# A change to a kernel

A Trainium2 kernel in raw Bass. Each change is traced through the code before it is run; then its result is given, and at the end why.

## The inputs

From the reference program:

~~~python
kernel_name = 'mk_gps_d4_gnn_r16_1f8160'
~~~

The reference program's inputs, by name, type and shape:

~~~text
x: float32 [3125, 256]
src: int32 [50000]
dst: int32 [50000]
edge_weight: float32 [50000]
L0_gnn_W: float32 [256, 256]
L0_gnn_att_src: float32 [4, 64]
L0_gnn_att_dst: float32 [4, 64]
L0_gnn_bias: float32 [256]
L0_gnn_gamma: float32 [256]
L0_gnn_beta: float32 [256]
L0_mix_w_qkv: float32 [256, 768]
L0_mix_b_qkv: float32 [768]
L0_mix_kln_g: float32 [32]
L0_mix_kln_b: float32 [32]
L0_mix_vln_g: float32 [32]
L0_mix_vln_b: float32 [32]
L0_mix_w1: float32 [256, 256]
L0_mix_b1: float32 [256]
L0_mix_w2: float32 [256, 256]
L0_mix_b2: float32 [256]
L0_ffn_gate_w: float32 [256, 8]
L0_ffn_gate_b: float32 [8]
L0_ffn_W1: float32 [8, 256, 512]
L0_ffn_b1: float32 [8, 512]
L0_ffn_W2: float32 [8, 512, 256]
L0_ffn_b2: float32 [8, 256]
L1_gnn_c1_w1: float32 [256, 256]
L1_gnn_c1_b1: float32 [256]
L1_gnn_c1_w2: float32 [256, 256]
L1_gnn_c1_b2: float32 [256]
L1_gnn_c1_g: float32 [256]
L1_gnn_c1_b: float32 [256]
L1_gnn_bn1_g: float32 [256]
L1_gnn_bn1_b: float32 [256]
L1_gnn_c2_w1: float32 [256, 256]
L1_gnn_c2_b1: float32 [256]
L1_gnn_c2_w2: float32 [256, 256]
L1_gnn_c2_b2: float32 [256]
L1_gnn_c2_g: float32 [256]
L1_gnn_c2_b: float32 [256]
L1_gnn_bn2_g: float32 [256]
L1_gnn_bn2_b: float32 [256]
L1_mix_W_qkv: float32 [256, 384]
L1_mix_W_out: float32 [128, 256]
L1_mix_b_out: float32 [256]
L1_ffn_Wg: float32 [256, 8]
L1_ffn_bg: float32 [8]
L1_ffn_bias: float32 [8]
L1_ffn_W1: float32 [8, 256, 512]
L1_ffn_b1: float32 [8, 512]
L1_ffn_W2: float32 [8, 512, 256]
L1_ffn_b2: float32 [8, 256]
L2_gnn_W: float32 [256, 256]
L2_gnn_att_src: float32 [8, 32]
L2_gnn_att_dst: float32 [8, 32]
L2_gnn_bias: float32 [256]
L2_gnn_gamma: float32 [256]
L2_gnn_beta: float32 [256]
L2_mix_W_qkv: float32 [256, 768]
L2_mix_b_qkv: float32 [768]
L2_mix_W_out: float32 [256, 256]
L2_mix_b_out: float32 [256]
L2_ffn_attention_mask: float32 [8, 1, 1, 256]
L2_ffn_wr: float32 [256, 1]
L2_ffn_br: float32 [1]
L2_ffn_w1: float32 [256, 1024]
L2_ffn_b1: float32 [1024]
L2_ffn_w2: float32 [1024, 256]
L2_ffn_b2: float32 [256]
L3_gnn_W1: float32 [256, 512]
L3_gnn_b1: float32 [512]
L3_gnn_W2: float32 [512, 512]
L3_gnn_b2: float32 [512]
L3_gnn_W3: float32 [512, 256]
L3_gnn_b3: float32 [256]
L3_mix_wq: float32 [256, 256]
L3_mix_wk: float32 [256, 256]
L3_mix_wv: float32 [256, 256]
L3_mix_wo: float32 [256, 256]
L3_mix_bo: float32 [256]
L3_mix_ln_k_g: float32 [64]
L3_mix_ln_k_b: float32 [64]
L3_mix_ln_v_g: float32 [64]
L3_mix_ln_v_b: float32 [64]
L3_ffn_Wr: float32 [256, 8]
L3_ffn_br: float32 [8]
L3_ffn_ln_g: float32 [8, 256]
L3_ffn_ln_b: float32 [8, 256]
L3_ffn_W1: float32 [8, 256, 1024]
L3_ffn_b1: float32 [8, 1024]
L3_ffn_W2: float32 [8, 1024, 256]
L3_ffn_b2: float32 [8, 256]
~~~

## The kernel

This version passes the check below. Parts that the changes do not touch are left out, as marked.

~~~python
import numpy as np
import concourse.bass as bass
from concourse import mybir
from contextlib import ExitStack
F32 = mybir.dt.float32
BF16 = mybir.dt.bfloat16
U16 = mybir.dt.uint16
I32 = mybir.dt.int32
ALU = mybir.AluOpType
ACT = mybir.ActivationFunctionType
AX = mybir.AxisListType.X
N, D, E = 3125, 256, 50000
P, T = 125, 25
CH = [(c * 500, 500) for c in range(4)] + [(2000 + c * 375, 375) for c in range(3)]
BIG = 1e30
# ... lines 16 to 26 left out
    def put(self, name, *key, by=1):
        v = self.value[name] = self.value.get(name, 0) + by
        assert v < 32000, name
        if key:
            self.steps[key] = (name, v)
        return self.sem(name), by
    def land(self, name, *key):
        return self.put(name, *key, by=16)
    def of(self, *key):
        name, v = self.steps.get(key, ("none", 1))
        return self.sem(name), v
# ... lines 38 to 50 left out
        before, self.held[i], self.where[key] = self.held[i], key, i
        return self.aps[i], before
    def of(self, *key):
        return self.aps[self.where.get(key, 0)]
# ... lines 55 to 62 left out
def bcast(v, n, k=1):
    s = list(v.shape)
    return v.unsqueeze(k).broadcast_to(s[:k] + [n] + s[k:])
def rows(v, n):
    return v.rearrange("(t p) f -> p t f", p=n)
def program(nc, inp, out):
    ctx = ExitStack()
    book = Book(lambda name: ctx.enter_context(nc.semaphore(name)))
    put, land, of, last = book.put, book.land, book.of, book.last
    arena = ctx.enter_context(nc.sbuf_tensor("arena", [128, WORDS], F32))
    banks = Banks([ctx.enter_context(nc.psum_tensor(f"bank{i}", [128, 512], F32)) for i in range(8)])
    def at(off, *dims, p=P, dt=F32):
        n = int(np.prod(dims))
        words = n if dt in (F32, I32) else (n + 1) // 2
        assert off + words <= WORDS, (off, words)
        v = arena[0:p, off:off + words]
        if dt != F32:
            v = v.bitcast(dt)
            v = v[:, 0:n]
        if len(dims) == 2:
            v = v.rearrange("p (a b) -> p a b", a=dims[0])
        elif len(dims) == 3:
            v = v.rearrange("p (a b c) -> p a b c", a=dims[0], b=dims[1])
        return v
    def dd(name, shape, dt=F32):
        return nc.dram_tensor(name, shape, dt, kind="Internal").ap()
    def vec_n(name):
        src = inp[name] if len(inp[name].shape) == 1 else inp[name].rearrange("a b -> (a b)")
        return src.partition_broadcast(P)
    def mat(src):
        return src.rearrange("(k p) f -> p k f", p=128)
    def vec_t(sp, dst, src):
        return sp.dma_start(dst, src.rearrange("(k p) -> p k", p=128), allow_slow_non_contiguous=True)
# ... lines 96 to 168 left out
    def norm_tiles_dve(e, g, src, dst, by=None, between=None):
        for i, (t0, t1) in enumerate(HALVES):
            for t in range(t0, t1):
                if by:
                    e.wait_ge(*of(*by(t)))
                ins = e.bn_stats(st6[:, t, :], src[:, t, :])
# ... lines 175 to 188 left out
            for t in range(t0, t1):
                if t % 2 == 0:
                    e.tensor_scalar(dst[:, t, :], src[:, t, :], mv[:, t, 0:1], rs[:, t:t + 1], ALU.subtract,
                                    ALU.mult).then_inc(*put("norm_v", g, "tile", t))
    def norm_tiles_act(e, g, src, dst, between=None):
        for i, (t0, t1) in enumerate(HALVES):
# ... lines 195 to 199 left out
            for t in range(t0, t1):
                if t % 2:
                    e.activation(dst[:, t, :], src[:, t, :], ACT.Identity, bias=rs2[:, t:t + 1],
                                 scale=rs[:, t:t + 1]).then_inc(*put("norm_s", g, "tile", t))
    def turn_pe(e, g, src, ready, gate=None):
        for c, (n0, w) in enumerate(CH):
            for kk in range(2):
# ... lines 207 to 209 left out
                for i in range(w // P):
# ... lines 211 to 213 left out
                    ins = e.transpose(ps[:, i * P:(i + 1) * P], src[:, t, kk * 128:(kk + 1) * 128], ident[0:P, 0:P])
# ... lines 215 to 328 left out
        for ps, before in pair:
# ... lines 330 to 672 left out
        ps, before = banks.take(g, "ctx", **HIGH)
# ... lines 674 to 784 left out
    def l2_mix_sp(e):
        e.dma_start(m2W, mat(inp["L2_mix_W_qkv"])).then_inc(*land("mix_w"))
        e.dma_start(m2b, inp["L2_mix_b_qkv"][0:512].partition_broadcast(P)).then_inc(*land("mix_w"))
        e.dma_start(m2bv, inp["L2_mix_b_qkv"][512:768].partition_broadcast(128)).then_inc(*land("mix_w"))
# ... lines 789 to 1041 left out
    class Moe:
        def __init__(self, g, pre, hid, fn, kind, gate_w, biases, affine=False, last=False):
# ... lines 1044 to 1066 left out
            self.cnt, self.tl, self.st, self.CM = at(o, 8), at(o + 8, 8), at(o + 16, 8), at(o + 24, 8, T)
            o += 224
            self.sl, self.shi, self.slo, self.wi = (at(o + i * 50, 2, T) for i in range(4))
# ... lines 1070 to 1090 left out
    def moe_sp(e, m):
# ... lines 1092 to 1105 left out
        def weights(k):
# ... lines 1107 to 1114 left out
            e.dma_start(m.b2[i], inp[m.pre + "_b2"][bass.ds(v, 1), :].rearrange("o f -> (o f)").partition_broadcast(128)
# ... lines 1116 to 1163 left out
        ps, before = banks.take(g, "rows_")
# ... lines 1165 to 1230 left out
    def moe_top2(e, m, V):
        src = V
        for r in range(2):
            dst, top = ((m.sel, m.m1), (m.o1, m.x1))[r]
            settle(e, e.tensor_reduce(top, src, AX, ALU.max), "moe_v")
            settle(e, e.tensor_tensor(m.eq, src, bcast(top, 8, 2), ALU.is_equal), "moe_v")
            settle(e, e.tensor_tensor(m.eq, m.eq, bcast(iota8, T), ALU.mult), "moe_v")
            settle(e, e.tensor_reduce(m.x1, m.eq, AX, ALU.max), "moe_v")
            settle(e, e.tensor_tensor(dst, m.eq, bcast(m.x1, 8, 2), ALU.is_equal), "moe_v")
            if r == 0:
                settle(e, e.scalar_tensor_tensor(out=m.V2, in0=m.sel, scalar=-3e38, in1=V, op0=ALU.mult, op1=ALU.add),
                       "moe_v")
                src = m.V2
        settle(e, e.tensor_tensor(m.V2, m.sel, m.o1, ALU.add), "moe_v", m.g, "picked")
    def moe_dve(e, m):
# ... lines 1246 to 1283 left out
        settle(e, e.memset(m.st[:, 0:1], 0.0), "moe_v")
        for i in range(1, 8):
            settle(e, e.tensor_tensor(m.st[:, i:i + 1], m.st[:, i - 1:i], m.tl[:, i - 1:i], ALU.add), "moe_v")
        for i in range(1, 8):
            settle(e, e.scalar_tensor_tensor(out=m.ei, in0=kj, scalar=m.st[:, i:i + 1], in1=m.ei, op0=ALU.is_ge,
# ... lines 1289 to 1291 left out
        settle(e, e.scalar_tensor_tensor(out=m.R, in0=bcast(m.st, T), scalar=float(SLOTS), in1=m.R, op0=ALU.mult,
                                         op1=ALU.add), "moe_v")
        for i, pick in enumerate((m.sel, m.o1)):
            for v, dst in ((m.R, m.sl), (m.cw, m.wi)):
                settle(e, e.tensor_tensor(m.TM, pick, v, ALU.mult), "moe_v")
                settle(e, e.tensor_reduce(dst[:, i, :], m.TM, AX, ALU.add), "moe_v")
        settle(e, e.tensor_scalar(m.shi, m.sl, 1.0 / 128, -127.0 / 256, ALU.mult, ALU.add), "moe_v")
        settle(e, e.tensor_scalar(m.shi, m.shi, MAGIC, None, ALU.add), "moe_v")
        settle(e, e.tensor_scalar(m.shi, m.shi, MAGIC, None, ALU.subtract), "moe_v")
        settle(e, e.scalar_tensor_tensor(out=m.slo, in0=m.shi, scalar=-128.0, in1=m.sl, op0=ALU.mult, op1=ALU.add), "moe_v")
        shi, slo, wi = (v.rearrange("p i t -> p (i t)") for v in (m.shi, m.slo, m.wi))
        e.wait_ge(*of(g, "table"))
        e.tensor_tensor(m.lo1, bcast(iota128[0:P, :], 2 * T), bcast(slo, 128, 2), ALU.is_equal).then_inc(*put("moe_v"))
        e.tensor_tensor(m.hi1, bcast(iota128[0:P, 0:64], 2 * T), bcast(shi, 64, 2), ALU.is_equal).then_inc(*put("moe_v"))
# ... lines 1306 to 1383 left out
    def l2_ffn_sp(e):
# ... lines 1385 to 1387 left out
        e.dma_start(f2row, row_of(0, 0, N).partition_broadcast(P)).then_inc(*land("row", "f2", "row"))
# ... lines 1389 to 1391 left out
        ps, before = banks.take(g, "wT")
# ... lines 1393 to 1426 left out
    def l2_ffn_dve(e):
# ... lines 1428 to 1437 left out
        for ci, (n0, w) in enumerate(CH):
            t0, t1 = n0 // P, (n0 + w) // P
            for t in range(t0, t1):
# ... lines 1441 to 1449 left out
                e.scalar_tensor_tensor(out=f2jk[:, lo:hi], in0=f2row[:, lo:hi], scalar=sc, in1=tri, op0=ALU.is_equal,
# ... lines 1451 to 1466 left out
    ROWS = KC // 4
# ... lines 1468 to 1475 left out
    iotaL, iotaP = at(Q0 + 4347, P, p=128), at(Q0 + 4472, 1, p=128)
# ... lines 1477 to 1502 left out
    def prep_pool(e):
        e.iota(iotaL.bitcast(I32), pattern=[[1, P]], base=0, channel_multiplier=0).then_inc(*put("prep_g"))
        e.iota(iotaP.bitcast(I32), pattern=[[1, 1]], base=0, channel_multiplier=1).then_inc(*put("prep_g"))
# ... lines 1506 to 1526 left out
    def edges_sp(e):
        e.dma_start(pDI, inp["dst"].rearrange("(p b) -> p b", b=NB)).then_inc(*land("edges", "p", "targets"))
        e.dma_start(pSI, inp["src"].rearrange("(p b) -> p b", b=NB)).then_inc(*land("edges"))
# ... lines 1530 to 1532 left out
    def prep_sp(e):
# ... lines 1534 to 1542 left out
        for i in range(NB // PB):
# ... lines 1544 to 1547 left out
            e.dma_start(pLR, LROW[i * PB:(i + 1) * PB, :].partition_broadcast(P)).then_inc(*land("prep_b"))
            e.dma_start(pZ[i % 2][P:P + 2], LIFT[0:2, i * PB:(i + 1) * PB, :]).then_inc(*land("prep_b"))
            e.dma_start(pX[i % 2][P + 1:P + 3, :, 2 * T:], LIFT[1:3, i * PB:(i + 1) * PB, :]).then_inc(
                *land("prep_b", "p", "piece", i))
        e.wait_ge(*of("x"))
    def prep_pe(e):
        e.wait_ge(*of("p", "tl"))
        for i, src in enumerate((pL, pCT, pNS)):
# ... lines 1556 to 1560 left out
            for q in range(4):
                ins = e.transpose(ps[0:100, q * 125:(q + 1) * 125], src[:, q * 100:(q + 1) * 100], ident[0:P, 0:P])
            ins.then_inc(*put("prep_p", "p", "rowmm", i))
        e.wait_ge(*of("p", "st"))
        for c in range(NB // 20):
# ... lines 1566 to 1568 left out
            e.wait_ge(*of("p", "sl", c))
# ... lines 1570 to 1620 left out
    def prep_dve(e):
        for v in (iotaL, iotaP):
# ... lines 1623 to 1636 left out
        for c, src in ((5, pDI), (2, pW), (0, pSI)):
            ins = e.tensor_copy(VAL[0:P, :, c], src)
# ... lines 1639 to 1651 left out
        e.tensor_tensor(pST, bcast(iotaL[0:P, 0:T], NB), bcast(pT, T, 2), ALU.is_equal).then_inc(*put("prep_v", "p", "st"))
        for c in range(NB // 20):
# ... lines 1654 to 1657 left out
            e.tensor_tensor(pSL[c % 2], bcast(iotaL[0:P, :], 20), bcast(pL[:, c * 20:(c + 1) * 20], P, 2),
                            ALU.is_equal).then_inc(*put("prep_v", "p", "sl", c))
        e.wait_ge(*of("p", "hist", NB // 20 - 1))
        settle(e, e.tensor_reduce(ncnt, pHB[:, :, 1:NB + 1], AX, ALU.add), "prep_v", "p", "count")
        e.tensor_scalar(nempty, ncnt, 0.0, None, ALU.is_equal).then_inc(*put("prep_v"))
# ... lines 1663 to 1678 left out
        def onehots(i, step):
            if i < NB // PB:
                x = pX[i % 2]
                if step == 0:
                    e.wait_ge(*of("p", "piece", i))
                    if i > 1:
                        e.wait_ge(*of("p", "pairsmm", 20 * i - 21))
                    e.tensor_scalar(x[0:P, :, 2 * T:], pLR, iotaP[0:P, :], None, ALU.is_equal).then_inc(*put("prep_v"))
                elif step == 1:
                    e.tensor_scalar(pZ[i % 2][0:P], pLR, iotaP[0:P, :], None, ALU.is_equal).then_inc(
# ... lines 1689 to 1732 left out
        settle(e, e.tensor_scalar(eTK, etid[0:T, :], iotaP[0:T, :], None, ALU.is_equal), "prep_v", "p", "tiles")
# ... lines 1734 to 1758 left out
    def order_pe(e):
# ... lines 1760 to 1768 left out
        for i, (key, src) in enumerate((("first", rPREV), ("neb", rNEXT))):
# ... lines 1770 to 1773 left out
            for g in range(4):
                ins = e.transpose(ps[:, g * ROWS:(g + 1) * ROWS], src[:, g * 128:(g + 1) * 128], ident[0:ROWS, 0:ROWS])
            ins.then_inc(*put("order_p", "o", key + "mm"))
        ps, before = banks.take("o", "rb")
# ... lines 1778 to 1785 left out
        ps, before = banks.take("o", "ends2")
# ... lines 1787 to 1796 left out
    def order_dve(e):
# ... lines 1798 to 1810 left out
        e.tensor_scalar(sRf, rPREV, -BIG, None, ALU.mult).then_inc(*put("order_v"))
# ... lines 1812 to 1816 left out
        settle(e, e.tensor_scalar(sRb, banks.of("o", "rb")[0:ROWS, :], -BIG, None, ALU.mult), "order_v", "o", "rb")
        for i, src in enumerate((sRf, sRb)):
            e.tensor_copy(rB[2 * i], src[:, 0:1].broadcast_to([ROWS, 8])).then_inc(*put("order_v"))
            settle(e, e.tensor_reduce(rB[2 * i + 1][:, 0:1], src, AX, ALU.min), "order_v")
            settle(e, e.tensor_copy(rB[2 * i + 1][:, 1:8], rB[2 * i + 1][:, 0:1].broadcast_to([ROWS, 7])), "order_v", "o",
                   "ends")
        e.memset(sRf[:, 0:1], -BIG).then_inc(*put("order_v"))
        e.memset(sRb[:, 0:1], -BIG).then_inc(*put("order_v"))
# ... lines 1825 to 1858 left out
                e.wait_ge(*of(*before))
            e.wait_ge(*of(m.g, "onehot", k))
            if m.heads:
                e.wait_ge(*of(m.g, "extra", k))
                e.wait_ge(*of(m.g, "weighed", k))
            else:
                e.wait_ge(*of(m.g, "rows", k))
            e.matmul(ps[0:P, 0:m.full], m.S[k % SRING], m.G[k % RING], start=True, stop=True).then_inc(
                *put("pass_p", m.g, "summed", k))
        upto(9 * KC)
    def pass_act(e, m, steps=None):
        upto = beside(steps)
        for k in range(KC):
            upto(k)
            if k >= RING:
                e.wait_ge(*of(m.g, "summed", k - RING))
            e.activation(m.G[k % RING][:, m.width:m.full], m.extra[:, k, :], ACT.Copy).then_inc(
                *put("pass_s", m.g, "extra", k))
        upto(9 * KC)
    def pass_dve(e, m, steps=None):
        upto = beside(steps)
        offs = []
        def onehot(k):
            if k < KC:
                if k >= SRING:
                    e.wait_ge(*of(m.g, "summed", k - SRING))
                if m.weight is None:
                    ins = e.tensor_scalar(m.S[k % SRING], iotaL, edl[:, k:k + 1], None, ALU.is_equal)
                else:
                    ins = e.tensor_scalar(m.S[k % SRING], iotaL, edl[:, k:k + 1], m.weight[:, k:k + 1], ALU.is_equal,
                                          ALU.mult)
                ins.then_inc(*put("pass_v", m.g, "onehot", k))
        def weigh(k):
            c = m.width // m.heads
            v = m.G[k % RING][:, 0:m.width].rearrange("p (h c) -> p h c", c=c)
            e.wait_ge(*of(m.g, "rows", k))
            e.tensor_tensor(v, v, bcast(m.factor[:, k, :], c, 2), ALU.mult).then_inc(*put("pass_v", m.g, "weighed", k))
        def add(k):
            if k % 16 == 0:
                offs[:] = [0] * 16 if e is count else nc.values_load_multi_w_load_instructions(
                    etidi[0:1, k:k + 16], engines=(mybir.EngineType.DVE,), min_val=0, max_val=(T - 1) * m.full,
                    skip_runtime_bounds_check_because="a tile's number, 0 to 24, times the width of a tile")[1]
            o = arena[0:P, bass.ds(offs[k % 16] + m.acc0, m.full)]
            e.wait_ge(*of(m.g, "summed", k))
            if k:
                e.wait_ge(*of(m.g, "added", k - 1))
            e.tensor_tensor(o, banks.of(m.g, "added", k)[0:P, 0:m.full], o, ALU.add).then_inc(*put("pass_v", m.g, "added", k))
        e.wait_ge(*last("pass_v"))
        onehot(0)
        onehot(1)
        lag = 2 if m.heads else 1
        for k in range(KC + lag):
            upto(k)
            onehot(k + 2)
            if m.heads and k < KC:
                weigh(k)
            if k >= lag:
                add(k - lag)
        upto(9 * KC)
        e.wait_ge(*last("pass_v"))
    class Gat:
        def __init__(self, g, pre, H, C, eps, ng, w0):
            self.g, self.pre, self.H, self.C, self.eps, self.looks = g, pre, H, C, eps, KC // 16 - ng
            self.table, self.terms = dd("TAB" + g, [N, H * (C + 1)]), dd("TERM" + g, [N, H])
            o = S0 + 6250
            self.h1 = at(o, T, H, C + 1)
            o += 6600
            self.asN, self.adN, self.slN, self.tmp = (at(o + i * 200, H, T) for i in range(4))
            self.hi, self.mid, self.lo = ([at(o + 800 + 100 * (3 * i + j), H, T, dt=BF16) for i in range(3)]
                                          for j in range(3))
            self.sl2 = at(o + 1700, H, T)
            o += 1900
            self.W = at(w0, 2, D + 2 * H, p=128)
            self.att = [at(w0 + 600 + 256 * i, D, p=128) for i in range(2)]
            self.Wa = at(w0 + 1200, 2, D, p=128)
            self.bi, self.ga, self.be = (at(o + 256 * i, D) for i in range(3))
            self.asT = at(o, T, H)
            self.asad = at(S0 + 12850, 2, 200)[:, :, 0:H * T].rearrange("p a (h t) -> p a h t", t=T)
            o += 1024
            assert o <= 28600
# ... lines 1939 to 1950 stand in the diff
                self.order += full[0:2] + half[0:1]
                full, half = full[2:], half[1:]
            self.as_ = at(XN0, KC, H, p=128)
            self.ds_ = at(S0 + 6250, KC, 2 * H, p=128)
            self.F = [at(B + 4096 * i, H, 512, p=ROWS) for i in range(2)]
            self.back = at(S0 + 6250, H, KC, p=128)
            self.ends = [at(B + 8192 + 8 * i, H, p=ROWS) for i in range(4)]
            self.endT = [at(B + 8232 + ROWS * i, ROWS, p=H) for i in range(4)]
            self.ex, self.fm = at(38500, KC, H, p=128), at(41828, KC, H, p=128)
            assert 41828 + KC * H <= Q0
            self.run = Pass(g, self.table, H * (C + 1), B, 6400, factor=self.ex, extra=self.fm)
# ... lines 1962 to 1968 stand in the diff
            e.dma_start(v, inp[a.pre + name].rearrange("a b -> (a b)").partition_broadcast(128)).then_inc(
                *land("gat_w", a.g, "loads"))
    def source_sp(e, a):
        e.wait_ge(*of(a.g, "ones"))
        for t0 in range(0, T, 5):
            e.wait_ge(*of(a.g, "out", t0 + 4))
            e.wait_ge(*of(a.g, "out", t0 + 3))
            e.dma_start(rows(a.table, P)[:, t0:t0 + 5, :], a.h1[:, t0:t0 + 5].rearrange("p t h c -> p t (h c)")).then_inc(
                *land("gat_t", a.g, "table"))
        e.wait_ge(*of(a.g, "term"))
        e.dma_start(rows(a.terms, P), a.asT).then_inc(*land("gat_u", a.g, "terms"))
    def source_pe(e, a):
        e.wait_ge(*of(a.g, "weights"))
        lin_n_pe(e, a.g, XT, 2, a.W, D + 2 * a.H, range(T))
    def source_act(e, a):
        for t in range(1, T, 2):
            e.wait_ge(*of(a.g, "mm", t))
            ps = banks.of(a.g, "out", t)[0:P, :]
            e.activation(a.h1[:, t, :, 0:a.C], ps[:, 0:D].rearrange("p (h c) -> p h c", c=a.C), ACT.Copy).then_inc(
                *put("gat_s"))
            e.activation(a.asad[:, :, :, t], ps[:, D:D + 2 * a.H].rearrange("p (a h) -> p a h", a=2), ACT.Copy).then_inc(
                *put("gat_s", a.g, "out", t))
    def source_weights_dve(e, a):
        e.wait_ge(*of(a.g, "loads"))
        for i, att in enumerate(a.att):
            settle(e, e.tensor_tensor(a.Wa, a.W[:, :, 0:D], bcast(att, 2), ALU.mult), "gat_v")
            settle(e, e.tensor_reduce(a.W[:, :, D + i * a.H:D + (i + 1) * a.H],
                                      a.Wa.rearrange("p k (h c) -> p k h c", c=a.C), AX, ALU.add), "gat_v", a.g, "weights")
    def source_dve(e, a):
        e.memset(a.h1[:, :, :, a.C], 1.0).then_inc(*put("gat_v", a.g, "ones"))
        for t in range(0, T, 2):
            e.wait_ge(*of(a.g, "mm", t))
            ps = banks.of(a.g, "out", t)[0:P, :]
            e.tensor_copy(a.h1[:, t, :, 0:a.C], ps[:, 0:D].rearrange("p (h c) -> p h c", c=a.C)).then_inc(*put("gat_v"))
            e.tensor_copy(a.asad[:, :, :, t], ps[:, D:D + 2 * a.H].rearrange("p (a h) -> p a h", a=2)).then_inc(
                *put("gat_v", a.g, "out", t))
        e.wait_ge(*of(a.g, "out", T - 2))
        e.wait_ge(*last("gat_v"))
        e.tensor_copy(a.asT, a.asN.rearrange("p h t -> p t h")).then_inc(*put("gat_v", a.g, "term"))
        settle(e, e.tensor_tensor(a.slN, a.asN, a.adN, ALU.add), "gat_v")
        settle(e, e.scalar_tensor_tensor(out=a.slN, in0=a.slN, scalar=0.2, in1=a.slN, op0=ALU.mult, op1=ALU.max), "gat_v")
    def logits_pool(e, a):
        e.wait_ge(*of(a.g, "terms"))
        for k in range(16 * a.looks, KC):
            if k > 16 * a.looks + 7:
                e.wait_ge(*of(a.g, "term", k - 8))
            e.indirect_dma_start(out=a.as_[:, k, :], out_offset=None, in_=a.terms[:, :],
                                 in_offset=bass.IndirectOffsetOnAxis(ap=eidx[:, k:k + 1], axis=0)).then_inc(
                *land("logit_g%d" % (k % 8), a.g, "term", k))
    def logits_sp(e, a):
        for n, i in enumerate(a.order):
            if n > 2:
                e.wait_ge(*of(a.g, "looked", a.order[n - 3]))
            if n == 2:
                e.wait_ge(*of(a.g, "terms"))
                for x in (1, 2):
                    e.wait_ge(*of(a.g, "adx", 6 * a.H - x))
# ... lines 2026 to 2033 stand in the diff
        n = 0
        for q in range(6 * H // 6):
            ps, before = banks.take(a.g, "dt", q)
            if before:
                e.wait_ge(*of(*before))
            tb = ps[:, :].bitcast(BF16)
            for u in range(6):
                j, s = (6 * q + u) // 3, u % 3
                src = (a.hi, a.mid, a.lo)[s][1 + j // H][:, j % H, :]
                ins = e.transpose(tb[0:T, u * 128:u * 128 + P], src, pIDB2[:, 0:P])
            ins.then_inc(*put("logit_p", a.g, "dtmm", q))
        e.wait_ge(*of(a.g, "dt", H - 1))
        for n in range(6 * H):
            ps, before = banks.take(a.g, "adx", n)
            if before:
                e.wait_ge(*of(*before))
            if n % 6 == 0:
                e.wait_ge(*of(a.g, "dt", n // 6))
            e.matmul(ps[0:P, 0:KC], a.dt[:, n, :], eTK, start=True, stop=True).then_inc(*put("logit_p", a.g, "adxmm", n))
        e.wait_ge(*of(a.g, "adx", 6 * H - 1))
        e.wait_ge(*of(a.g, "adx", 6 * H - 2))
    def logits_pe(e, a):
# ... lines 2056 to 2062 stand in the diff
                if before:
                    e.wait_ge(*of(*before))
                for j in range(per):
                    k = c * per + j
                    o = ps[:, j * HT:(j + 1) * HT]
                    for s in range(3):
                        e.matmul(o, sl[:, k * 128:(k + 1) * 128], a.as3[s], start=(s == 0), stop=False)
                    ins = e.matmul(o, st[:, k * 128:(k + 1) * 128], a.big, start=False, stop=True)
                ins.then_inc(*put("logit_p", a.g, "asmm", i, c))
            for c in range(H // 4):
                ps, before = banks.take(a.g, "ds", i, c)
                if before:
                    e.wait_ge(*of(*before))
                per2 = 64 // H
                for j in range(per2):
                    k = c * per2 + j
                    ins = e.matmul(ps[:, j * 6 * H:(j + 1) * 6 * H], dl[:, k * 128:(k + 1) * 128],
                                   a.adx[:, :, i * 16 + k], start=True, stop=True)
                ins.then_inc(*put("logit_p", a.g, "dsmm", i, c))
            book.steps[a.g, "looked", i] = book.steps[a.g, "dsmm", i, H // 4 - 1]
    def spread_act(e, a):
        H = a.H
        for n in range(6 * H):
            if n % 2:
                e.wait_ge(*of(a.g, "adxmm", n))
                e.activation(a.adx[:, n, :], banks.of(a.g, "adx", n)[0:P, 0:KC], ACT.Copy).then_inc(
                    *put("logit_s", a.g, "adx", n))
    def spread_dve(e, a):
        H = a.H
        settle(e, e.tensor_copy(pIDB2[:, 0:P], ident[0:P, 0:P]), "logit_v")
        for i, src in enumerate((a.asN, a.adN, a.slN)):
            settle(e, e.tensor_copy(a.hi[i], src), "logit_v")
            settle(e, e.tensor_tensor(a.tmp, src, a.hi[i], ALU.subtract), "logit_v")
            settle(e, e.tensor_copy(a.mid[i], a.tmp), "logit_v")
# ... lines 2097 to 2103 stand in the diff
            e.tensor_copy(a.dt[:, 6 * q:6 * q + 6, :], banks.of(a.g, "dt", q)[0:T, :].bitcast(BF16)[:, 0:768].rearrange(
                "p (u c) -> p u c", c=128)[:, :, 0:P]).then_inc(*put("logit_v", a.g, "dt", q))
        for n in range(6 * H):
            if n % 2 == 0:
                e.wait_ge(*of(a.g, "adxmm", n))
                e.tensor_copy(a.adx[:, n, :], banks.of(a.g, "adx", n)[0:P, 0:KC]).then_inc(
                    *put("logit_v", a.g, "adx", n))
    def logits_dve(e, a):
        H, HT = a.H, a.H * T
        per = 512 // HT - (1 if H == 4 else 0)
        def hots(n):
            if n < KC // 16:
                i = a.order[n]
                e.wait_ge(*of(a.g, "piece", i))
# ... lines 2118 to 2125 stand in the diff
            hots(n + 1)
            for c in range(16 // per if i < a.looks else 0):
                e.wait_ge(*of(a.g, "asmm", i, c))
                k = i * 16 + c * per
                e.tensor_reduce(a.as_[:, k:k + per, :].rearrange("p k h -> p (k h)"),
                                banks.of(a.g, "as", i, c)[:, 0:per * HT].rearrange("p (x t) -> p x t", t=T), AX,
                                ALU.max).then_inc(*put("logit_v", a.g, "as", i, c))
            per2 = 64 // H
            for c in range(H // 4):
                e.wait_ge(*of(a.g, "dsmm", i, c))
                k = i * 16 + c * per2
                e.tensor_reduce(a.ds_[:, k:k + per2, :].rearrange("p k j -> p (k j)"),
                                banks.of(a.g, "ds", i, c)[:, 0:per2 * 6 * H].rearrange("p (x s) -> p x s", s=3), AX,
                                ALU.add).then_inc(*put("logit_v", a.g, "ds", i, c))
        for k in range(KC - 8, KC):
            e.wait_ge(*of(a.g, "term", k))
        e.wait_ge(*last("logit_v"))
        settle(e, e.tensor_tensor(a.as_, a.as_, a.ds_[:, :, 0:H], ALU.add), "logit_v")
        settle(e, e.scalar_tensor_tensor(out=a.as_, in0=a.as_, scalar=0.2, in1=a.as_, op0=ALU.mult, op1=ALU.max), "logit_v")
        settle(e, e.tensor_tensor(a.ex, a.as_, a.ds_[:, :, H:2 * H], ALU.max), "logit_v", a.g, "logits")
    def largest_pe(e, a):
        H = a.H
        e.wait_ge(*of(a.g, "logits"))
        for h in range(H):
            v = a.ex[:, :, h].rearrange("p (r g) -> p g r", g=4)
            for i in range(2):
                ps, before = banks.take(a.g, "row", i, h)
                if before:
                    e.wait_ge(*of(*before))
                for g in range(4):
                    if i == 0:
                        ins = e.transpose(ps[0:ROWS, g * 128:(g + 1) * 128], v[:, g, :], ident[:, :])
                    else:
                        ins = e.matmul(ps[0:ROWS, (3 - g) * 128:(4 - g) * 128], v[:, g, :], J128, start=True, stop=True)
                ins.then_inc(*put("big_p", a.g, "rowmm", i, h))
        for i in range(2):
            ps, before = banks.take(a.g, "end", i)
            if before:
                e.wait_ge(*of(*before))
            e.wait_ge(*of(a.g, "ends", i))
            e.matmul(ps[0:H, 0:ROWS], a.ends[i], J104 if i else ident[0:ROWS, 0:ROWS], start=True, stop=True).then_inc(
                *put("big_p", a.g, "endmm", i))
            ps, before = banks.take(a.g, "in", i)
            if before:
                e.wait_ge(*of(*before))
            e.wait_ge(*of(a.g, "carry", i))
            e.transpose(ps[0:ROWS, 0:H], a.endT[2 * i], ident[0:H, 0:H]).then_inc(*put("big_p", a.g, "inmm", i))
            if i:
                e.wait_ge(*of(a.g, "in", 1))
                ps, before = banks.take(a.g, "in", 2)
                if before:
                    e.wait_ge(*of(*before))
                e.matmul(ps[0:ROWS, 0:H], J104, a.ends[3], start=True, stop=True).then_inc(*put("big_p", a.g, "inmm", 2))
        for i in range(2):
            e.wait_ge(*of(a.g, "scanned", i))
            for h in range(H):
                ps, before = banks.take(a.g, "col", i, h)
                if before:
                    e.wait_ge(*of(*before))
                for g in range(4):
                    gg = 3 - g if i else g
                    ins = e.transpose(ps[:, g * ROWS:(g + 1) * ROWS], a.F[i][:, h, gg * 128:(gg + 1) * 128],
                                      ident[0:ROWS, 0:ROWS])
                ins.then_inc(*put("big_p", a.g, "colmm", i, h))
        for h in range(H):
            ps, before = banks.take(a.g, "turned", h)
            if before:
                e.wait_ge(*of(*before))
            e.wait_ge(*of(a.g, "col", 1, h))
            e.matmul(ps[:, 0:KC], J128, a.back[:, h, :], start=True, stop=True).then_inc(*put("big_p", a.g, "turnmm", h))
    def largest_act(e, a):
        for h in range(a.H):
            e.wait_ge(*of(a.g, "rowmm", 1, h))
            e.activation(a.F[1][:, h, :], banks.of(a.g, "row", 1, h)[0:ROWS, :], ACT.Copy).then_inc(
                *put("big_s", a.g, "row", 1, h))
        for h in range(a.H):
            e.wait_ge(*of(a.g, "colmm", 1, h))
            e.activation(a.back[:, h, :], banks.of(a.g, "col", 1, h)[:, 0:KC], ACT.Copy).then_inc(
                *put("big_s", a.g, "col", 1, h))
        e.wait_ge(*of(a.g, "less"))
        e.activation(a.ex, a.ex, ACT.Exp).then_inc(*put("big_s", a.g, "ex"))
    def largest_dve(e, a):
        H = a.H
# ... lines 2209 to 2211 left out
        def scan(i):
            for h in range(H):
                ins = e.tensor_tensor_scan(a.F[i][:, h, :], (sRf, sRb)[i], a.F[i][:, h, :], -BIG, ALU.add, ALU.max)
            return ins
        for i in range(2):
# ... lines 2217 to 2224 left out
            settle(e, e.tensor_tensor_scan(v, sB[2 * i + 1][0:H, :], v, -BIG, ALU.add, ALU.max), "big_v")
            e.memset(c[:, 0:1], -BIG).then_inc(*put("big_v"))
# ... lines 2227 to 2232 left out
            src = banks.of(a.g, "in", 2 if i else 0)[0:ROWS, 0:H]
            e.wait_ge(*last("big_v"))
            settle(e, e.tensor_tensor(a.F[i][:, :, 0], src, a.F[i][:, :, 0], ALU.max), "big_v", a.g, "in", 2 if i else 0)
# ... lines 2236 to 2266 left out
    def join_dve(e, a):
        H, C = a.H, a.C
        W = H * (C + 1)
        acc, exs, den = a.run.acc, a.node[0], a.node[1]
        sl = a.slN.rearrange("p h t -> p t h")
        v = acc[:, :, 0:W].rearrange("p t (h c) -> p t h c", c=C + 1)
        settle(e, e.tensor_tensor(den, sl, bcast(nempty, H, 2), ALU.mult), "join_v")
        settle(e, e.tensor_tensor(den, den, acc[:, :, W:W + H], ALU.add), "join_v")
        settle(e, e.tensor_tensor(exs, sl, den, ALU.subtract), "join_v", a.g, "own")
# ... lines 2276 to 2320 left out
    def table_sp(e, g, table, src, done):
        for t0 in range(0, T, 5):
            for t in range(t0, t0 + 5):
                e.wait_ge(*of(*done(t)))
            e.dma_start(rows(table, P)[:, t0:t0 + 5, :], src[:, t0:t0 + 5, :]).then_inc(*land("table", g, "table"))
# ... lines 2326 to 2343 left out
    def conv_pe(e, g, src, wa, wb, bias, ready=None, steps=None):
        e.wait_ge(*of(*(("c1", "loads") if ready else (g, "weights"))))
        for ci, (n0, w) in enumerate(CH):
# ... lines 2347 to 2349 left out
            lin_n_pe(e, g, src, 2, wa, D, range(n0 // P, (n0 + w) // P), bias=bias[0:1, :], sem="conv_p")
# ... lines 2351 to 2754 left out
    def vector_program(e):
# ... lines 2756 to 2776 left out
        norm_dve(e, "n0f", lambda t: ("a0", "joined", t // 5))
# ... lines 2778 to 2798 left out
        norm_dve(e, "n2f", lambda t: ("a2", "joined", t // 5))
# ... lines 2800 to 2945 left out
~~~

## The check

Each version is built for the chip and then run in the instruction-level simulator with its race detector on. The run must end, and the outputs must be finite and agree with the reference within bounds. A version can fail by a data race, a semaphore race, a deadlock, NaN or inf, wrong values, a read of memory that it has not written, or a refusal by the build. The simulator fills memory that was never written with NaN and refuses most reads of bytes that still belong to an earlier tile. The race detector takes semaphore waits and drains, with what follows from them, as order. Queue order serves between TensorE's matmuls and transposes, except in the row-tile case below; on another engine it does not order a compute instruction's write after an earlier compute instruction's read, whatever the distance. It also counts as data races, when nothing orders them, two engines on one PSUM bank and 32-partition quadrant, reads included; two matmuls from different row tiles of one tiling mode into one bank and quadrant; and two Pool instructions in which different Q7 cores both read or both write the same 16 partitions, the cores being counted from each operand's start partition. A wait on an engine's compute instruction covers its earlier compute instructions. Most reads of SBUF or PSUM bytes last written under another tensor's name are refused, padding included.

## Change 1, to the kernel above

~~~diff
--- before.py
+++ after.py
@@ -1939,12 +1939,12 @@
             B = 28600
             self.dt = at(XN0 + (2800 if H == 4 else KC * H), 6 * H, P, p=T, dt=BF16)
             self.as3 = [at(44800 + 100 * j, H * T, dt=BF16) for j in range(3)]
-            self.big = at(45100, H * T, p=T, dt=BF16)
+            self.big = at(45100, H * T, dt=BF16)
             self.adx = at(B, 6 * H, KC, p=P, dt=BF16)
-            self.pieces = [[at(38600 + 3072 * i + 1024 * j, 2048, p=(P, P, T)[j], dt=BF16) for j in range(3)]
+            self.pieces = [[at(38600 + 3072 * i + 1024 * j, 2048, p=128, dt=BF16) for j in range(3)]
                            for i in range(2)]
             i = XN0 + KC * H
-            self.pieces.append([at(i, 2048, p=P, dt=BF16), at(i + 1024, 2048, p=P, dt=BF16), at(27550, 2048, p=T, dt=BF16)])
+            self.pieces.append([at(v, 2048, p=128, dt=BF16) for v in (i, i + 1024, 27550)])
             full, half = list(range(self.looks)), list(range(self.looks, KC // 16))
             self.order = []
             while full or half:
@@ -1962,7 +1962,7 @@
             assert self.run.end <= S0, self.run.end
             self.out = at(XN0, T, D)
             self.node = [at(12900 + 200 * i, T, H) for i in range(4)]
-    gats = [Gat("a0", "L0_gnn", 4, 64, 1e-16, 9, 28600), Gat("a2", "L2_gnn", 8, 32, 0.0, 12, 36000)]
+    gats = [Gat("a0", "L0_gnn", 4, 64, 1e-16, 8, 28600), Gat("a2", "L2_gnn", 8, 32, 0.0, 8, 36000)]
     def source_loads_sp(e, a):
         e.dma_start(a.W[:, :, 0:D], mat(inp[a.pre + "_W"])).then_inc(*land("gat_w"))
         for v, name in zip(a.att, ("_att_src", "_att_dst")):
@@ -2026,8 +2026,11 @@
             for j, src in enumerate((SLR, DLR, STR)):
                 if i >= a.looks and j != 1:
                     continue
-                e.dma_start(a.pieces[n % 3][j], src.rearrange("r j -> (r j)")[i * 2048:(i + 1) * 2048].partition_broadcast(
-                    (P, P, T)[j])).then_inc(*land("logit_p%d" % (n % 3), a.g, "piece", i))
+                if j == 2:
+                    e.wait_ge(*of(a.g, "blank", n % 3))
+                w = (128, 128, 32)[j]
+                e.dma_start(a.pieces[n % 3][j][0:w], src.rearrange("r j -> (r j)")[i * 2048:(i + 1) * 2048].partition_broadcast(
+                    w)).then_inc(*land("logit_p%d" % (n % 3), a.g, "piece", i))
     def spread_pe(e, a):
         H = a.H
         e.wait_ge(*of(a.g, "parts"))
@@ -2056,7 +2059,7 @@
         H, HT = a.H, a.H * T
         per = 512 // HT - (1 if H == 4 else 0)
         for n, i in enumerate(a.order):
-            sl, dl, st = a.pieces[n % 3]
+            sl, dl, st = (v[0:P] for v in a.pieces[n % 3])
             e.wait_ge(*of(a.g, "hots", i))
             for c in range(16 // per if i < a.looks else 0):
                 ps, before = banks.take(a.g, "as", i, c)
@@ -2097,7 +2100,7 @@
             settle(e, e.tensor_tensor(a.lo[i], a.tmp, a.mid[i], ALU.subtract), "logit_v", a.g, "parts")
         for s in range(3):
             e.tensor_copy(a.as3[s], (a.hi, a.mid, a.lo)[s][0].rearrange("p h t -> p (h t)")).then_inc(*put("logit_v"))
-        e.tensor_scalar(a.big.rearrange("p (h t) -> p h t", t=T), bcast(iotaL[0:T, 0:T], H), iotaP[0:T, :], -BIG,
+        e.tensor_scalar(a.big.rearrange("p (h t) -> p h t", t=T), bcast(iotaL[0:P, 0:T], H), iotaP[0:P, :], -BIG,
                         ALU.not_equal, ALU.mult).then_inc(*put("logit_v"))
         for q in range(H):
             e.wait_ge(*of(a.g, "dtmm", q))
@@ -2118,8 +2121,11 @@
                 for j, v in enumerate(a.pieces[n % 3]):
                     if i >= a.looks and j != 1:
                         continue
-                    ins = e.tensor_scalar(v, v, iotaP[0:(P, P, T)[j], :], None, ALU.is_equal)
+                    w = (P, P, 32)[j]
+                    ins = e.tensor_scalar(v[0:w], v[0:w], iotaP[0:w, :], None, ALU.is_equal)
                 ins.then_inc(*put("logit_v", a.g, "hots", i))
+        for n in range(3):
+            e.memset(a.pieces[n][2], 0.0).then_inc(*put("logit_v", a.g, "blank", n))
         hots(0)
         e.wait_ge(*of(a.g, "table"))
         for n, i in enumerate(a.order):
~~~

### Trace

Step 1. The hunks in order.
- `big` grows from T=25 to 125 partitions, at word 45100.
- All nine `pieces` views become `p=128`. The third piece of slot 2 stays at word 27550.
- `gats` changes `ng` from 9 and 12 to 8 and 8, so `looks` and `order` change.
- `logits_sp` waits for `blank` before each j=2 load and loads 128, 128 or 32 partitions.
- `logits_pe` slices the pieces to `[0:P]`.
- `spread_dve` fills `big` on 125 partitions.
- `hots` compares 125, 125 or 32 partitions, and three new VectorE memsets clear `a.pieces[n][2]`, each with a `logit_v` increment named `blank`.

Step 2. Loop counts. ROWS = KC//4, and `for k in range(16 * a.looks, KC)` together with `range(self.looks, KC // 16)` needs KC. `J104` multiplied against ROWS-wide operands gives ROWS = 104, so KC = 416 and KC//16 = 26. `looks` becomes 18 for both layers, which leaves 8 halves. Each trip of `self.order += full[0:2] + half[0:1]` appends 0, 1, 18; then 2, 3, 19; and so on up to 14, 15, 25. The ninth trip appends 16, 17 and an empty half, giving 26 entries. In `logits_pool` k starts at 288 and ends at 415, or 128 gathers. The final waits for `term` 408 to 415 are all met. The `as` reductions cover k = 0 to 287: for H=4, per = 5-1 = 4 with four chunks, and for H=8, per = 2 with eight chunks. Every column of `as_` has a writer.

Step 3. Is K=125 in the `big` matmul numerically neutral? `st` now has 125 rows. Rows 0 to 24 hold the one-hot. Rows 25 to 31 compare tile numbers 0 to 24 with 25 to 31, giving 0. Rows 32 to 124 keep the memset's 0. In `big`, rows 25 and above hold -1e30 in every column, since t never equals p; times 0 that is a zero contribution and finite. Sums are unchanged. Both operands start at partition 0, and 125 rows fit the array.

Step 4. Can the new wait deadlock? At n=0 SP issues j=0 and j=1, then waits for `blank` 0. VectorE reaches the memsets after `spread_dve`, whose waits are on `dtmm` and `adxmm`. PE produces those after `parts` and `dt`, neither of which needs a piece load. `hots(0)` follows all three memsets. No cycle appears in the printed lines.

Step 5. Slots 0 and 1. The third pieces occupy words 40648 to 41672 and 43720 to 44744. The load into partitions 0 to 31 follows `blank`, the compare follows `piece`, and the PE wait on `hots` is a later count of the same `logit_v` engine stream, so it covers the memset of partitions 32 to 124. Later loads rewrite only partitions 0 to 31, and rows 32 and above stay zero. `as3` begins at 44800, past the end of slot 1. Whatever earlier phases kept in partitions 25 to 127 of these words is in omitted lines.

Step 6. Slot 2 at n=2. In `order`, positions 2, 5, ..., 23 hold halves 18 to 25, so slot 2 never loads j=2. The memset `e.memset(a.pieces[n][2], 0.0)` for n=2 still runs and writes words 27550 to 28574 on all 128 partitions. Who else uses those words? In `Gat.__init__`, `o = S0 + 6250`, then +6600, then +1900, gives `o = S0 + 14750`. There `self.asT = at(o, T, H)` is placed, 100 or 200 words long. Then `o += 1024; assert o <= 28600` bounds S0 by 12826.

Step 7. Where is S0? Its definition is omitted. 27550 - 14750 = 12800, exactly twice 6400. The value also fits `self.run.end <= S0` with an area from 6400, and it fits under the assertion with 26 words to spare. With S0 = 12800 the third piece starts exactly where `sl2` ends, on `asT`'s first word. S0 would have to be at most 12700 for H=4, or 12600 for H=8, to miss the overlap. The existing guard in `logits_sp`, `if n == 2: e.wait_ge(*of(a.g, "terms"))`, is what a slot 2 lying on `asT` needs: it holds the first load of slot 2 until the store has finished reading.

Step 8. Is the memset held behind that store? The reader is SP's `e.dma_start(rows(a.terms, P), a.asT).then_inc(*land("gat_u", a.g, "terms"))`, issued after SP waits for `term`. `term` is VectorE's copy into `asT`, so the store starts after the copy. VectorE then runs `spread_dve`, whose waits reach only PE work and its own earlier instructions. PE's waits there include `parts`, `dt` and `adx`; none is `terms`. In `logits_dve` the three memsets stand before `hots(0)` and before `e.wait_ge(*of(a.g, "table"))`. Even `table` counts `gat_t`, not `gat_u`. SP's own `terms` wait comes at n=2, after SP has needed `blank` 0, so it orders SP loads and not the VectorE memset. Pool waits for `terms`, but VectorE sees Pool's results only at the closing `term` waits.

The Trainium skill's DMA page says that the completion semaphore is the ordering a kernel has for a transfer. Here VectorE consumes no such completion before overwriting the source. Long compute between the two may make the store finish first in time, but that is no order. The call sequence in `vector_program` is omitted; the printed bodies show no closing wait.

Step 9. Slots 0 and 1 of slot-2-like overlaps: `pieces[2][0]` and `[1]` lie over `dt` (for H=4, XN0+1664 against XN0+2800), and the kept `adx` waits at n=2 still guard them. The memset does not touch those two.

Step 10. Remaining operands. The memset is VectorE on SBUF with bf16, start partition 0, and 2048 elements fit. `iotaP[0:32]` is within its 128 partitions. `bcast(iotaL[0:P, 0:T], H)` matches the `(h t)` view of `big`. No build refusal shows.

Step 11. Weighing. Arithmetic, counts and liveness hold. The standing fault is the slot 2 memset over `asT` against the `terms` store that reads it, met first in layer a0. The detector would report it on any schedule, since nothing orders the two. The uncertainty is the omitted S0 and the omitted call order; the constant 27550 and the existing guard both point to the overlap. The forecast is a data race.

Verdict before the run: it fails with a data race (chance of passing: 12 in 100).

### Result

The version failed with a data race.

~~~text
RaceCondition: Single-core race (core 0)
WRITE(arena) without proper synchronization with prior op READ(arena) that updates gat_u to 32, but this WRITE only waited on gat_u >= 16. The prior op is SDMA packets on HWDGE queue of SP (qSPDynamicHW) engines 0,1,2,3,4 (#343 on engine 0).
Prior Instruction I-96931 :  SP DMACopy wait:S[gat_v]>=66 out=[dt.float32@TERMa2_set:[[8, 125], [1000, 25], [1, 8]]] in=[dt.float32@arena_set+27550:[[51200, 125], [8, 25], [1, 8]]] queue=qSPDynamicHW mode=Copy oob_is_err=True cce_op=AluOpType.bypass single_packet=False ant_dge_precooked=True  update:S[gat_u]+=16
Current Instruction I-53815 : DVE Memset out=[dt.uint32@arena_set+27550:[[51200, 128], [1, 1024]]] mode=Const constant=0  update:S[logit_v]++1
~~~

## Trying a fix

Steps 6 to 8 found this fault: the DVE Memset at arena+27550, slot 2's third piece, lacks order behind the a2 terms store that takes gat_u to 32; only 16 was waited for. No j=2 load uses slot 2, so its memset has to go; slots 0 and 1 keep theirs.

~~~diff
--- before.py
+++ after.py
@@ -2125,5 +2125,5 @@
                     ins = e.tensor_scalar(v[0:w], v[0:w], iotaP[0:w, :], None, ALU.is_equal)
                 ins.then_inc(*put("logit_v", a.g, "hots", i))
-        for n in range(3):
+        for n in range(2):
             e.memset(a.pieces[n][2], 0.0).then_inc(*put("logit_v", a.g, "blank", n))
         hots(0)
~~~

With 18 full looks and 8 halves, slot 2 receives only halves 18 to 25. They skip j=2, so neither the blank wait, the compare nor the matmul needs that piece cleared. Slots 0 and 1 still get zeros in partitions 32 to 127, and the logit_v counts follow the book. The remaining risk is a second fault after the reported memset, for instance the wider big in a2 meeting a neighbour whose place is in a left-out line. Chance of passing: 88 in 100.

The patched version passed the check.

The run confirms that without the clear at word 27550 the check passes, though the patched version was not run on a chip. The patch cures the fault and adds no wait. It gives up only a clear that no load, compare or matmul used. If `order` ever put a full look in slot 2, `logits_sp` would wait for a `blank` that nobody signals, and the clear would then have to be ordered behind the `terms` store, for instance by a wait for `terms`.

## Why change 1 failed

The deciding rule is the DMA page's: a compute engine's write is ordered behind a DMA's read of the same bytes by the full completion count. Before the change no printed VectorE write to slot 2's third piece needed that order, because slot 2 takes only j=1 loads and nothing wrote that piece. Nothing on a chip holds the memset back either, so zeros could enter the terms table. Whether the spread work in between usually hides this is not run.

The trace in hindsight. The forecast was right, and steps 6 to 8 reached the real pair. Step 7 inferred S0 = 12800, whose definition is left out; 27550 in the message confirms the overlap. Its remark that the third piece starts exactly where `sl2` ends holds only for H=8; for H=4 `sl2` has 100 words and ends at S0 + 14650, 100 words lower. The overlap with `asT` does not depend on it.

Step 11, "met first in layer a0", is false: the reported store is `TERMa2`. Its "on any schedule" has no support for a0, where no race was reported; what ordered that layer, if anything, is not printed. Step 8 rested on the omitted call order.

Step 9, "`pieces[2][0]` and `[1]` lie over `dt` (for H=4", is false for `[0]`: it covers XN0+1664 to XN0+2688, below `dt` at XN0+2800. For H=4 only `[1]`, XN0+2688 to XN0+3712, overlaps; for H=8 both do.

The patched version's pass settles the doubts of steps 3 to 5 for the simulator.

To carry over. When a clear on a compute engine is added to a buffer that shares words with a DMA's source, check that something orders this engine behind that read, such as its wait for the full completion count of that very DMA, or for something that is itself ordered behind that count, and check that the buffer needs the clear at all. A wait held by the queue that later loads the buffer does not cover the clear unless the clear is ordered behind that wait.
